# A change to a kernel

A Trainium2 kernel in raw Bass. Each change is traced through the code before it is run; then its result is given, and at the end why.

## The inputs

From the reference program:

~~~python
kernel_name = 'mk_adaln_d1_jaxref_r8_02bd31'
~~~

The reference program's inputs, by name, type and shape:

~~~text
L0_attn_x: float32 [8, 512, 128]
L0_attn_Wq: float32 [128, 128]
L0_attn_Wk: float32 [128, 128]
L0_attn_Wv: float32 [128, 256]
L0_attn_Wg: float32 [128, 256]
L0_attn_gk_w1: float32 [128, 16]
L0_attn_gk_w2: float32 [16, 128]
L0_attn_gk_b: float32 [128]
L0_attn_Wo: float32 [256, 128]
L0_attn_rms_w: float32 [64]
L0_ffn_router_w: float32 [8, 128]
L0_ffn_w1: float32 [8, 512, 128]
L0_ffn_w2: float32 [8, 128, 512]
L0_c: float32 [8, 128]
L0_wmod: float32 [128, 768]
~~~

## The kernel

This version passes the check below. Parts that the changes do not touch are left out, as marked.

~~~python
from contextlib import ExitStack
import numpy as np
import concourse.bass as bass
from concourse import mybir
F32 = mybir.dt.float32
F32R = mybir.dt.float32r
I32, U32 = mybir.dt.int32, mybir.dt.uint32
ALU = mybir.AluOpType
ACT = mybir.ActivationFunctionType
AX = mybir.AxisListType
P = 128
B, T, D = 8, 512, 128
H, HK, HV = 4, 32, 64
DK, DV = H * HK, H * HV
LR = 16
C = T // P
SUB = 32
NS = P // SUB
E, HID = 8, 512
KH = HID // P
HB = 2
KB = KH // HB
EPS = 1e-5
GATE_NORM = 16.0
MODS = 6
N = B * T
TOP = 2
BT = 256
BH = BT // P
REG = N + BT
SPARE = E * REG
ROWS = SPARE + BT
RING = 4
NBLK = (TOP * N + E * (BT - 1)) // BT
TURN = 8
EARLY = B - 2
EB = 16
LATE = NBLK - EB
assert EB % TURN == 0 and EB * BT <= TOP * T * EARLY - E * (BT - 1) + BT - 1
TURNS = (LATE - 2) // TURN
HELD = 5
CLASSES = 3
VE = CLASSES * E
SNAPS = sorted({EARLY - 1, B - 3, B - 2, B - 1})
CLOSED = [(TOP * T * (B - 2 + k) + E * (BT - 1)) // BT for k in range(CLASSES - 1)]
WARM = (12, 0)
RW = D + 2
KW = NS * (P + SUB)
LW = P + E
def build_program(nc, x, cT, wmod, wq, wk, wvg, gk_w1, gk_w2, gk_b, wo, rms_w, rwT, w1T, w2T, out):
    rows_dram = nc.dram_tensor("expert_rows", (ROWS, RW), F32, kind="Internal").ap()
    y_dram = nc.dram_tensor("expert_out", (TOP * N, D), F32, kind="Internal").ap()
    gate_dram = nc.dram_tensor("gate_rows", (1, B * 2 * D), F32, kind="Internal").ap()
    with ExitStack() as ctx:
        def sb(name, shape, dt=F32):
            return ctx.enter_context(nc.sbuf_tensor(name, shape, dt))
        def bank(name):
            return ctx.enter_context(nc.psum_tensor(name, [P, 512], F32))
        def sem(name):
            return ctx.enter_context(nc.semaphore(name))
# ... lines 61 to 64 left out
        X = sb("X", [P, B, C, D])
# ... lines 66 to 71 left out
        XR = [sb(f"XR{r}", [P, BH, RW]) for r in range(RING)]
# ... lines 73 to 76 left out
        G = [sb(f"G{u}", [P, KH, BT]) for u in range(2)]
        YS = [sb(f"YS{r}", [P, BH, D]) for r in range(TURN)]
        a_ctx = ExitStack()
        def sa(name, shape, dt=F32):
            return a_ctx.enter_context(nc.sbuf_tensor(name, shape, dt))
        CT = sa("CT", [P, B])
# ... lines 83 to 88 left out
        RmsW = sa("RmsW", [P, 1])
        Causal = sa("Causal", [P, P])
        Earlier = sa("Earlier", [P, P])
        Ones = sa("Ones", [P, P])
        HeadMask = sa("HeadMask", [P, H, HV])
        IotaE = sa("IotaE", [P, E])
        EpsC = sa("EpsC", [P, 1])
        Place = sa("Place", [P, B, TOP, C], I32)
        RegE = sa("RegE", [P, E])
        Jn = sa("Jn", [P, NBLK])
        SC = sa("SC", [P, 4, B])
        SilC = sa("SilC", [P, B])
        Cols = sa("Cols", [P, 4, B])
        WoB = sa("WoB", [P, 2, D])
        St6 = sa("St6", [P, 2, C, 6])
        Pad = sa("Pad", [P, 1])
        MV = sa("MV", [P, 2, C, 2])
        LnV, Rstd = sa("LnV", [P, 2, C]), sa("Rstd", [P, 2, C])
        Nmr = sa("Nmr", [P, C])
        Xh = sa("Xh", [P, C, D])
        HT = sa("HT", [P, T])
        H2T = sa("H2T", [P, T])
        Rl, Ln1 = sa("Rl", [P, T]), sa("Ln1", [P, T])
        Cum = sa("Cum", [P, C, NS, SUB])
        Dif = sa("Dif", [P, T])
        EK, EQ = sa("EK", [P, T]), sa("EQ", [P, T])
        Fx, Fe = sa("Fx", [P, C, NS, NS]), sa("Fe", [P, C, NS, NS])
        Fst = sa("Fst", [P, C, NS])
        Decay = sa("Decay", [P, C])
        KT = sa("KT", [P, C, KW])
        KE = sa("KE", [P, C - 1, NS, SUB])
        QE = sa("QE", [P, T])
        QB = sa("QB", [P, H, T])
        QS = sa("QS", [P, C - 1, NS, SUB])
        VG = sa("VG", [P, C, DV])
        Sg = [sa(f"Sg{u}", [P, C, DV]) for u in range(2)]
        KEt = sa("KEt", [P, 3, P])
        PT = [sa(f"PT{i}", [P, H, P]) for i in range(2)]
        S = [sa(f"S{c}", [P, DV]) for c in range(3)]
        Stmp = sa("Stmp", [P, 2, DV])
        Sgn = Stmp[0:B].rearrange("p a v -> p (a v)").rearrange("p (j d) -> p j d", j=4)
        O = sa("O", [P, C, DV])
        Ms = sa("Ms", [P, 2, C * H])
        OT = sa("OT", [P, 2, T])
# ... lines 133 to 136 left out
        H2 = sa("H2", [P, C, D])
        HR = [sa(f"HR{u}", [P, TOP, C, RW]) for u in range(2)]
# ... lines 139 to 161 left out
        Y = sb("Y", [P, B, TOP, C, D])
# ... lines 163 to 174 left out
        CNT = C * E
        def is_early(j):
            return isinstance(j, int) and j < EB
        def slot_of(j, r):
            return j if is_early(j) else r
        def slot_free(eng, j, r, turn):
            if not is_early(j):
                wait(eng, f"ysc{r}", (turn - EB // TURN + 1) * (16 * BH))
        def bank_x(j, r):
            return ((psK, psS1) if is_early(j) else (psK, psT))[r % 2]
        def bank_h(j, r):
            return (pjA, pjB) if is_early(j) or r % 2 else (psS0, psS1)
        def bank_y(j, r):
            return psD if is_early(j) or r % 2 else psO
        names = ("c_in wmod_in gl_in proj_in attn_in w1_in w2_in xin0 xin1 xin2 ident_a ident const hmask count0 "
                 "silu_act silu_dve cols_ps cols rows_all_ps rows_all rows_ab rows_mul rows_fin gate_row gate "
                 "wgl_ps wgl neg_b wo_fin bn1 mv1 lnv1 rstd1 nmr xhat1 xT1 hT gl_ps relu gl_sb ex1 ln1 cum dif fd "
                 "expk expq fx q_ps k_ps vg_ps vg sg khat koff ke qe qblk qs ket_ps ket ds_ps dt_ps s_st s_tmp "
                 "sc_ps pt o_ps sq o_sb ms lnms rms onrm oT_ps oT wo_b at_ps x2 bn2 mv2 lnv2 rstd2 xhat2 xT2 h2T "
                 "lg_ps row_h row_id top at sel2 sel carry count pos_ps slot place2 slotu sh ex sum w01 scat0 scat1 held "
                 "w_lo steps table0 cnt_ps cnt_sb table tab_row tab_e pad_at padrow pads "
                 "xt_ps xt_hi xt_lo w1_b h_ps gelu y_ps ys ids xblk0 xblk1 xblk2 xblk3 "
                 "ysc0 ysc1 ysc2 ysc3 ysc4 ysc5 ysc6 ysc7 ysc8 ysum ygb yfin out_dma ").split()
        names += [f"y_in{b}" for b in range(B)]
        s = {n: sem(n) for n in names}
        def wait(eng, name, value):
            if isinstance(value, int) and value <= 0:
                return
            eng.wait_ge(s[name], value)
        block = ctx.enter_context(nc.Block())
        def last(b):
            return b == B - 1
        def part(piece, which):
            return lambda b, u: piece(b, u, which)
        def pipeline(eng, order, turns, drain, extra, **piece):
            steps = [(word.split(":")[0], int(word.split(":")[1])) for word in order.split()]
            assert sorted(n for n, k in steps) == sorted(piece)
            rest = []
            for t in range(-max(k for n, k in steps), B - min(k for n, k in steps)):
                for name, k in steps:
                    if 0 <= t + k < B:
                        if t < turns:
                            piece[name](t + k, (t + k) % 2)
                        else:
                            rest.append((name, t + k))
            done = [word.split(":") for word in drain.split() if ":" in word]
            assert sorted(rest) == sorted((name, int(b)) for name, b in done)
            for word in drain.split():
                if ":" in word:
                    name, b = word.split(":")
                    piece[name](int(b), int(b) % 2)
                else:
                    extra(word)
        def block_pipeline(a, b, c):
            def step(j, r, turn, rest):
                if rest >= 2:
                    a(j + 2, (r + 2) % TURN, turn + (r + 2) // TURN)
                if rest >= 1:
                    b(j + 1, (r + 1) % TURN, turn + (r + 1) // TURN)
                c(j, r, turn)
            def early(word):
                if word == "fill":
                    a(0, 0, 0)
                    a(1, 1, 0)
                    b(0, 0, 0)
                    return
                first, _, end = word.partition("-")
                for j in range(int(first), int(end or first) + 1):
                    step(j, j % TURN, j // TURN, 2)
            return step, early
        def run_blocks(eng, step, then=lambda j: None):
            with eng.Fori(0, TURNS) as i:
                for r in range(TURN):
                    step(i * TURN + (EB + r), r, i + EB // TURN, 2)
            for j in range(EB + TURNS * TURN, NBLK):
                step(j, j % TURN, j // TURN, NBLK - 1 - j)
                then(j)
        def nothing(j, r, turn):
            pass
# ... lines 254 to 278 left out
            def first_row(j):
                return sp.value_load(Tab[0:1, 0, j:j + 1] if isinstance(j, int) else Tab[0:1, 0, bass.ds(j, 1)], min_val=0, max_val=SPARE)
            def load(at, r):
                sp.dma_start(XR[r][:], rows_dram[bass.ds(at, BT), :].rearrange("(j p) d -> p j d", p=P)).then_inc(s[f"xblk{r}"], 16)
            def next_load(j, r):
                wait(sp, "xt_ps", j + (1 - RING))
                wait(sp, "ids", j + (1 - RING))
                load(first_row(j), r)
# ... lines 287 to 303 left out
            def results(blocks):
                for r in range(TURN):
                    sp.wait_ge(s[f"ysc{r}"], 16 * BH * (1 + sum(j % TURN == r for j in range(EB, blocks))))
                sp.wait_ge(s[f"ysc{TURN}"], 16 * BH * (EB - TURN))
            yv = y_dram.rearrange("(b p n) d -> p b (n d)", p=P, b=B)
            def fetch(b):
                sp.dma_start(Y[:, b, :, :, :].rearrange("p k c d -> p (k c d)"), yv[:, b, :]).then_inc(s[f"y_in{b}"], 16)
            ov = out.rearrange("b (c p) d -> p b c d", p=P)
            def store(b):
                sp.wait_ge(s["yfin"], b + 1)
                sp.dma_start(ov[:, b, :, :], X[:, b, :, :]).then_inc(s["out_dma"], 16)
# ... lines 315 to 365 left out
            def carry_wait():
                nc.gpsimd.tensor_tensor(PadP[:], IdRw[:, 0:1], IdRw[:, 0:1], ALU.mult).then_inc(s["held"], 1)
# ... lines 368 to 379 left out
            def c(j, r, turn):
                wait(pool, "held", j + B - 1 if isinstance(j, int) and j < HELD else j + B)
                wait(pool, "ys", j * BH + BH)
                carry_wait()
                to = slot_of(j, r)
                for half in range(BH):
                    nc.gpsimd.indirect_dma_start(
                        y_dram, bass.IndirectOffsetOnAxis(ap=Ids[to][:, half, 0:1], axis=0), YS[to][:, half, :], None,
                        bounds_check=TOP * N - 1, oob_is_err=False).then_inc(s[f"ysc{min(to, TURN)}"], 16)
# ... lines 389 to 392 left out
        def _(act):
            loaded = []
            def table(name):
                if loaded != [name]:
                    loaded[:] = [name]
                    nc.scalar.preload_act_table_set(name)
            LOG, SILU, GELU = "natural_log_exp_and_others", "silu_and_others", "gelu_and_others"
# ... lines 400 to 402 left out
            act.wait_ge(s["silu_act"], 1)
            nc.scalar.activation(SC[:, 1, :], SC[:, 0, :], ACT.Exp, scale=-1.0).then_inc(s["silu_act"], 1)
            act.wait_ge(s["silu_act"], 2)
            nc.scalar.activation(SC[:, 2, :], SC[:, 1, :], ACT.Ln, bias=1.0).then_inc(s["silu_act"], 1)
            act.wait_ge(s["silu_dve"], 1)
            nc.scalar.activation(SC[:, 3, :], SC[:, 3, :], ACT.Exp).then_inc(s["silu_act"], 1)
            def setup():
                act.wait_ge(s["cols_ps"], 1)
                for j in range(4):
                    nc.scalar.activation(Cols[:, j, :], bSetup[:, j * B:(j + 1) * B], ACT.Identity, bias=float(j % 2)).then_inc(s["cols"], 1)
                act.wait_ge(s["rows_all_ps"], 1)
                nc.scalar.copy(Wmod[0:B, 0:2 * D], bRows[0:B, 0:2 * D]).then_inc(s["rows_all"], 1)
                act.wait_ge(s["wgl_ps"], 1)
                nc.scalar.copy(Wgl[:], bWgl[:, 0:DK]).then_inc(s["wgl"], 1)
            def root(b, k, mv, lnv, out):
                table(LOG)
                if b == 0:
                    act.wait_ge(s["const"], 1)
                wait(act, mv, C * b + C)
                nc.scalar.activation(LnV[:, k, :], MV[:, k, :, 1], ACT.Ln, bias=EpsC[:]).then_inc(s[lnv], 1)
                wait(act, lnv, b + 1)
                nc.scalar.activation(Rstd[:, k, :], LnV[:, k, :], ACT.Exp, scale=-0.5).then_inc(s[out], 1)
            def r1(b, u):
                root(b, 0, "mv1", "lnv1", "rstd1")
            def r2(b, u):
                root(b, 1, "mv2", "lnv2", "rstd2")
            def n1(b, u):
                wait(act, "nmr", b + 1)
                wait(act, "xT1", b)
                for c in range(C):
                    ins = nc.scalar.activation(Xh[:, c, :], X[:, b, c, :], ACT.Identity, scale=Rstd[:, 0, c:c + 1], bias=Nmr[:, c:c + 1])
                ins.then_inc(s["xhat1"], 1)
                if b == 0:
                    setup()
            def ht(b, u):
                if b == 0:
                    act.wait_ge(s["cols"], 4)
                wait(act, "xT1", b + 1)
                wait(act, "gl_ps", b)
                wait(act, "q_ps", b)
                wait(act, "k_ps", b)
                wait(act, "vg_ps", C * b)
                nc.scalar.activation(HT[:], bXT[:], ACT.Identity, scale=Cols[:, 1, b:b + 1],
                                     bias=Cols[:, 0, b:b + 1]).then_inc(s["hT"], 1)
            def rl(b, u):
                wait(act, "gl_ps", b + 1)
                wait(act, "cum", C * b)
                wait(act, "neg_b", 1)
                nc.scalar.activation(Rl[:], bGl[:], ACT.Relu, bias=NegGb[:], scale=-1.0).then_inc(s["relu"], 1)
            def ab(b, u):
                wait(act, "gl_ps", b + 1)
                wait(act, "cum", C * b)
                nc.scalar.activation(Ln1[:], bGl[:], ACT.Abs, bias=Gb[:]).then_inc(s["gl_sb"], 1)
            def ex(b, u):
                table(LOG)
                wait(act, "gl_sb", b + 1)
                nc.scalar.activation(Ln1[:], Ln1[:], ACT.Exp, scale=-1.0).then_inc(s["ex1"], 1)
            def ln(b, u):
                table(LOG)
                wait(act, "ex1", b + 1)
                nc.scalar.activation(Ln1[:], Ln1[:], ACT.Ln, bias=1.0).then_inc(s["ln1"], 1)
            def ek(b, u):
                table(LOG)
                wait(act, "dif", b + 1)
                wait(act, "khat", b)
                nc.scalar.activation(EK[:], Dif[:], ACT.Exp, scale=1.0 / GATE_NORM).then_inc(s["expk"], 1)
            def eq(b, u):
                table(LOG)
                wait(act, "dif", b + 1)
                wait(act, "qe", b)
                nc.scalar.activation(EQ[:], Dif[:], ACT.Exp, scale=-1.0 / GATE_NORM).then_inc(s["expq"], 1)
            def fx(b, u):
                table(LOG)
                wait(act, "fd", 2 * b + 2)
                wait(act, "koff", 3 * b)
                wait(act, "ke", b)
                wait(act, "qs", b)
                wait(act, "s_st", 3 * b)
                nc.scalar.activation(Fe[:], Fx[:], ACT.Exp, scale=1.0 / GATE_NORM).then_inc(s["fx"], 1)
                nc.scalar.activation(Fst[:], Cum[:, :, :, SUB // 2 - 1], ACT.Exp, scale=-1.0 / GATE_NORM).then_inc(s["fx"], 1)
                nc.scalar.activation(Decay[:], Cum[:, :, NS - 1, SUB - 1], ACT.Exp, scale=-1.0 / GATE_NORM).then_inc(s["fx"], 1)
            def qb(b, u):
                wait(act, "qe", b + 1)
                wait(act, "sc_ps", C * b)
                for h in range(H):
                    nc.scalar.activation(QB[:, h, :], QE[:], ACT.Copy, scale=HeadMask[:, h, 0:1]).then_inc(s["qblk"], 1)
            def vg(b, u, c):
                wait(act, "vg_ps", C * b + c + 1)
                wait(act, "o_ps", C * (b - 1) + c + 1)
                wait(act, "ds_ps" if c < 2 else "dt_ps", b if c < 3 else 0)
                nc.scalar.copy(VG[:, c, :], bV[c][:, 0:DV]).then_inc(s["vg"], 1)
            def sg(b, u, c):
                table(SILU)
                wait(act, "vg_ps", C * b + c + 1)
                wait(act, "o_sb", 2 * (b - 2) + c // 2 + 1)
                nc.scalar.activation(Sg[u][:, c, :], bV[c][:, DV:], ACT.Silu).then_inc(s["sg"], 1)
            def kev(b, u):
                wait(act, "ket_ps", b + 1)
                wait(act, "ds_ps", b)
                wait(act, "dt_ps", b)
                nc.scalar.copy(KEt[:], bKet[:, 0:3 * P].rearrange("p (c k) -> p c k", c=3)).then_inc(s["ket"], 1)
            def sq(b, u, half):
                wait(act, "o_ps", C * b + 2 * half + 2)
                wait(act, "ms", b)
                if b == 0:
                    act.wait_ge(s["gate_row"], 16)
                nc.scalar.activation(Sq[:, 2 * half:2 * half + 2, :], bO[half][:].rearrange("p (c v) -> p c v", c=2),
                                     ACT.Square).then_inc(s["sq"], 1)
            def rm(b, u):
                table(LOG)
                wait(act, "ms", b + 1)
                nc.scalar.activation(Ms[:, 1, :], Ms[:, 0, :], ACT.Ln, scale=1.0 / HV, bias=EpsC[:]).then_inc(s["lnms"], 1)
                wait(act, "lnms", b + 1)
                nc.scalar.activation(Ms[:, 1, :], Ms[:, 1, :], ACT.Exp, scale=-0.5).then_inc(s["rms"], 1)
            def ot(b, u, j):
                wait(act, "oT_ps", 2 * b + j + 1)
                wait(act, "at_ps", b)
                nc.scalar.copy(OT[:, j, :], bOT[j][:]).then_inc(s["oT"], 1)
            def h2t(b, u):
                wait(act, "xT2", b + 1)
                wait(act, "lg_ps", 2 * b)
                nc.scalar.activation(H2T[:], bH2T[:], ACT.Identity, scale=Cols[:, 3, b:b + 1],
                                     bias=Cols[:, 2, b:b + 1]).then_inc(s["h2T"], 1)
            def be(b, u, j):
                wait(act, "lg_ps", 2 * b + j + 1)
                if j == 0:
                    wait(act, f"scat{u}", (b - u) * (16 * TOP * C // 2))
                h2 = bLg[j][:, 0:2 * LW].rearrange("p (o c w) -> p o c w", o=1, c=2)[:, :, :, 0:D].to_broadcast([P, TOP, 2, D])
                nc.scalar.copy(HR[u][:, :, 2 * j:2 * j + 2, 0:D], h2).then_inc(s["row_h"], 1)
                if j == 1:
                    nc.scalar.copy(HR[u][:, :, :, D:D + 1].rearrange("p k c o -> p k (c o)").bitcast(I32), Place[:, b, :, :]).then_inc(s["row_id"], 1)
            def sex(b, u):
                table(LOG)
                wait(act, "sh", b + 1)
                wait(act, "w01", b)
                nc.scalar.activation(Ex[:], Sh[:], ACT.Exp).then_inc(s["ex"], 1)
            def b(j, r, turn):
                for n in range(HB):
                    k = slice(n * KB, (n + 1) * KB)
                    table(GELU)
                    wait(act, "h_ps", j * HB + (n + 1))
                    if n == 0:
                        wait(act, "y_ps", j - 1)
                    nc.scalar.activation(G[r % 2][:, k, :], bank_h(j, r)[n][:].rearrange("p (k t) -> p k t", k=KB),
                                         ACT.Gelu).then_inc(s["gelu"], 1)
            def a(j, r, turn):
                wait(act, "xt_ps", j + 1)
                wait(act, "h_ps", j * HB - HB)
                nc.scalar.copy(XThi[r % 2][:], bank_x(j, r)[:, 0:BT]).then_inc(s["xt_hi"], 1)
            def c(j, r, turn):
                wait(act, "y_ps", j + 1)
                slot_free(act, j, r, turn)
                wait(act, "ids", j + 1)
                to = slot_of(j, r)
                y = bank_y(j, r)[:, 0:BT].rearrange("p (h d) -> p h d", h=BH)
                for half in range(BH):
                    nc.scalar.activation(YS[to][:, half, :], y[:, half, :], ACT.Copy,
                                         scale=Ids[to][:, half, 1:2].bitcast(F32)).then_inc(s["ys"], 1)
            step, early_blocks = block_pipeline(a, b, c)
            def weights(j):
                act.wait_ge(s["tab_e"], 1)
                at = act.value_load(Tab[0:1, 1, j:j + 1], min_val=0, max_val=E - 1)
                nc.scalar.copy(W1b[j][:], W1[:, bass.ds(at, 1), :, :].rearrange("p o a n -> p (o a) n")).then_inc(s["w1_b"], 1)
            def early(word):
                if word in ("weights0", "weights1"):
                    weights(int(word[-1]))
                elif word == "fill_a":
                    a(0, 0, 0)
                    a(1, 1, 0)
                elif word == "fill_b":
                    b(0, 0, 0)
                else:
                    early_blocks(word)
            pipeline(act, (
                "ek:0 rm:-1 vg1:0 eq:0 sg0:0 ot0:-1 ot1:-1 kev:0 qb:0 sg1:0 vg2:0 sg2:0 sg3:0 ht:1 r2:-1 r1:2 "
                "ab:1 rl:1 ex:1 ln:1 h2t:-1 vg3:0 be0:-1 be1:-1 sq0:0 n1:2 sq1:0 vg0:1 fx:1 sex:-1"),
                     B - 1, (
                "ek:7 rm:6 vg1:7 eq:7 sg0:7 ot0:6 ot1:6 kev:7 qb:7 sg1:7 vg2:7 sg2:7 sg3:7 r2:6 weights0 h2t:6 "
                "vg3:7 weights1 be0:6 be1:6 sq0:7 sq1:7 fill_a sex:6 rm:7 fill_b 0 1 ot0:7 ot1:7 2 r2:7 3 4 "
                "h2t:7 5 be0:7 be1:7 sex:7 6-15"), early,
                     r1=r1, n1=n1, ht=ht, rl=rl, ab=ab, ex=ex, ln=ln, ek=ek, eq=eq, fx=fx, qb=qb, kev=kev,
                     vg0=part(vg, 0), vg1=part(vg, 1), vg2=part(vg, 2), vg3=part(vg, 3),
                     sg0=part(sg, 0), sg1=part(sg, 1), sg2=part(sg, 2), sg3=part(sg, 3),
                     sq0=part(sq, 0), sq1=part(sq, 1), rm=rm, ot0=part(ot, 0), ot1=part(ot, 1),
                     r2=r2, h2t=h2t, be0=part(be, 0), be1=part(be, 1), sex=sex)
            run_blocks(act, step)
        @block.vector
        def _(dve):
            v = nc.vector
            dve.wait_ge(s["silu_act"], 3)
            v.scalar_tensor_tensor(SC[:, 3, :], CT[:], 0.0, SC[:, 2, :], ALU.min, ALU.subtract).then_inc(s["silu_dve"], 1)
            dve.wait_ge(s["silu_act"], 4)
            v.tensor_tensor(SilC[:], CT[:], SC[:, 3, :], ALU.mult).then_inc(s["silu_dve"], 1)
            dve.wait_ge(s["silu_dve"], 2)
            def setup():
                v.memset(HeadMask[:], 0.0).then_inc(s["hmask"], 1)
                dve.wait_ge(s["hmask"], 1)
                for h in range(H):
                    v.memset(HeadMask[h * HK:(h + 1) * HK, h, :], 1.0).then_inc(s["hmask"], 1)
                dve.wait_ge(s["gl_in"], 48)
                v.tensor_scalar(NegGb[:], Gb[:], -1.0, None, ALU.mult).then_inc(s["neg_b"], 1)
                dve.wait_ge(s["rows_all"], 1)
                gates, sg, ab = RowsAll, Sgn[:, 0:2, :], Sgn[:, 2:4, :]
                v.tensor_scalar(sg, gates, 0.0, 2.0, ALU.is_ge, ALU.mult).then_inc(s["rows_ab"], 1)
                v.tensor_scalar(ab, gates, -1.0, None, ALU.mult).then_inc(s["rows_ab"], 1)
                dve.wait_ge(s["rows_ab"], 2)
                v.scalar_tensor_tensor(ab, gates, 0.25, ab, ALU.max, ALU.max).then_inc(s["rows_mul"], 1)
                dve.wait_ge(s["rows_mul"], 1)
                v.scalar_tensor_tensor(gates, sg, -1.0, ab, ALU.add, ALU.mult).then_inc(s["rows_fin"], 1)
                dve.wait_ge(s["const"], 11)
                v.tensor_copy(Count[0:1, :, C:], RegE[0:1, :].rearrange("p (e o) -> p e o", o=1)).then_inc(s["count0"], 1)
                dve.wait_ge(s["hmask"], 1 + H)
                dve.wait_ge(s["count0"], 1)
            def low(n):
                dve.wait_ge(s["w1_in"], 16)
                e = slice(2 * n, 2 * n + 2)
                v.tensor_copy(W1[:, e, 0, :], W1[:, e, 1, :].bitcast(F32)).then_inc(s["w_lo"], 1)
                dve.wait_ge(s["w_lo"], 2 * n + 1)
                v.tensor_tensor(W1[:, e, 1, :], W1[:, e, 1, :].bitcast(F32), W1[:, e, 0, :].bitcast(F32), ALU.subtract).then_inc(s["w_lo"], 1)
            def stats(b, k, bn, mv):
                for c in range(C):
                    v.bn_stats(St6[:, k, c, :], X[:, b, c, :]).then_inc(s[bn], 1)
                wait(dve, bn, C * b + C)
                v.memset(Pad[:], 0.0)
                for c in range(C):
                    v.bn_aggr(MV[:, k, c, :], St6[:, k, c, :]).then_inc(s[mv], 1)
            def st1(b, u):
                dve.wait_ge(s[f"xin{b}" if b < 2 else "xin2"], 16)
                stats(b, 0, "bn1", "mv1")
            def nb(b, u):
                wait(dve, "rstd1", b + 1)
                wait(dve, "xhat1", b)
                v.scalar_tensor_tensor(Nmr[:], MV[:, 0, :, 0], -1.0, Rstd[:, 0, :], ALU.mult, ALU.mult).then_inc(s["nmr"], 1)
                if b == 0:
                    setup()
            def st2(b, u):
                wait(dve, "x2", b + 1)
                v.memset(Pad[:], 0.0)
                stats(b, 1, "bn2", "mv2")
            def n2(b, u):
                wait(dve, "rstd2", b + 1)
                wait(dve, "xT2", b)
                for c in range(C):
                    v.tensor_scalar(H2[:, c, :], X[:, b, c, :], MV[:, 1, c, 0:1], Rstd[:, 1, c:c + 1],
                                    ALU.subtract, ALU.mult).then_inc(s["xhat2"], 1)
            def scan(b, u):
                wait(dve, "ln1", b + 1)
                wait(dve, "relu", b + 1)
                wait(dve, "fx", 3 * b)
                for c in range(C):
                    t = slice(c * P, (c + 1) * P)
                    v.tensor_tensor_scan(Cum[:, c, :, :].rearrange("p i s -> p (i s)"), Ln1[:, t], Rl[:, t], 0.0,
                                         ALU.add, ALU.add).then_inc(s["cum"], 1)
                if 0 < b <= 4:
                    low(b - 1)
            ref = Cum[:, :, :, SUB // 2 - 1:SUB // 2]
            def dif(b, u):
                wait(dve, "cum", C * b + C)
                wait(dve, "expk", b)
                wait(dve, "expq", b)
                v.tensor_tensor(Dif[:].rearrange("p (n s) -> p n s", s=SUB), Cum[:].rearrange("p c i s -> p (c i) s"),
                                ref.rearrange("p c i o -> p (c i) o").to_broadcast([P, C * NS, SUB]), ALU.subtract).then_inc(s["dif"], 1)
            def fd(b, u):
                wait(dve, "cum", C * b + C)
                wait(dve, "fx", 3 * b)
                src = ref.rearrange("p c i o -> p c (i o)")
                v.tensor_tensor(Fx[:, :, 0:3, :], src.rearrange("p c (o i) -> p c o i", o=1).to_broadcast([P, C, 3, NS]),
                                ref[:, :, 1:NS, :].to_broadcast([P, C, 3, NS]), ALU.subtract).then_inc(s["fd"], 1)
                v.tensor_tensor(Fx[:, :, 3, :], src, Cum[:, :, NS - 1, SUB - 1:SUB].to_broadcast([P, C, NS]), ALU.subtract).then_inc(s["fd"], 1)
            kdiag = KT[:].rearrange("p c (i w) -> p c i w", w=P + SUB)[:, :, :, 0:SUB]
            def khat(b, u):
                wait(dve, "k_ps", b + 1)
                wait(dve, "expk", b + 1)
                wait(dve, "sc_ps", C * b)
                v.tensor_tensor(kdiag, bK[:].rearrange("p (c i s) -> p c i s", c=C, i=NS),
                                EK[:].rearrange("p (c i s) -> p c i s", c=C, i=NS), ALU.mult).then_inc(s["khat"], 1)
            def kt(b, u):
                wait(dve, "khat", b + 1)
                wait(dve, "fx", 3 * b + 1)
                for i in range(1, NS):
                    v.tensor_tensor(KT[:, :, i * P:i * P + i * SUB].rearrange("p c (j s) -> p c j s", s=SUB), kdiag[:, :, 0:i, :],
                                    Fe[:, :, i - 1, 0:i].rearrange("p c (j o) -> p c j o", o=1).to_broadcast([P, C, i, SUB]),
                                    ALU.mult).then_inc(s["koff"], 1)
            def ke(b, u):
                wait(dve, "khat", b + 1)
                wait(dve, "fx", 3 * b + 1)
                wait(dve, "ket_ps", b)
                v.tensor_tensor(KE[:], kdiag[:, 0:C - 1], Fe[:, 0:C - 1, NS - 1, :].rearrange("p c (j o) -> p c j o", o=1).to_broadcast([P, C - 1, NS, SUB]),
                                ALU.mult).then_inc(s["ke"], 1)
            def qe(b, u):
                wait(dve, "wo_fin", 1)
                wait(dve, "q_ps", b + 1)
                wait(dve, "expq", b + 1)
                wait(dve, "qblk", H * b)
                v.scalar_tensor_tensor(QE[:], bQ[:], float(HK ** -0.5), EQ[:], ALU.mult, ALU.mult).then_inc(s["qe"], 1)
            def qs(b, u):
                wait(dve, "qe", b + 1)
                wait(dve, "fx", 3 * b + 2)
                wait(dve, "o_ps", C * b)
                v.tensor_tensor(QS[:], QE[:, P:].rearrange("p (c i s) -> p c i s", c=C - 1, i=NS),
                                Fst[:, 1:, :].rearrange("p c (i o) -> p c i o", o=1).to_broadcast([P, C - 1, NS, SUB]),
                                ALU.mult).then_inc(s["qs"], 1)
            hm = HeadMask[:].rearrange("p h v -> p (h v)")
            cm = Causal[:].rearrange("p (o t) -> p o t", o=1).to_broadcast([P, H, P])
            def mk(b, u, c):
                wait(dve, "sc_ps", C * b + c + 1)
                wait(dve, "o_ps", C * b + c - 1)
                v.tensor_tensor(PT[c % 2][:], bSc[c][:].rearrange("p (h t) -> p h t", h=H), cm,
                                ALU.mult).then_inc(s["pt"], 1)
            def sta(b, u):
                wait(dve, "ds_ps", b + 1)
                wait(dve, "dt_ps", b + 1)
                wait(dve, "o_ps", C * b - 2)
                v.tensor_tensor(S[0][:], bDs[:, 0:DV], hm, ALU.mult).then_inc(s["s_st"], 1)
                for c in (1, 2):
                    v.tensor_tensor(Stmp[:, c - 1, :], bDs[:, DV:2 * DV] if c == 1 else bDt[:, 0:DV], hm,
                                    ALU.mult).then_inc(s["s_tmp"], 1)
            def stb(b, u):
                wait(dve, "fx", 3 * b + 3)
                wait(dve, "o_ps", C * b)
                for c in (1, 2):
                    wait(dve, "s_tmp", 2 * b + c)
                    wait(dve, "s_st", 3 * b + c)
                    v.scalar_tensor_tensor(S[c][:], S[c - 1][:], Decay[:, c:c + 1], Stmp[:, c - 1, :],
                                           ALU.mult, ALU.add).then_inc(s["s_st"], 1)
            def gt(b, u, half):
                wait(dve, "sq", 2 * b + half + 1)
                wait(dve, "sg", C * b + 2 * half + 2)
                wait(dve, "oT_ps", 2 * b)
                c = slice(2 * half, 2 * half + 2)
                v.tensor_tensor(O[:, c, :], bO[half][:].rearrange("p (c v) -> p c v", c=2), Sg[u][:, c, :], ALU.mult).then_inc(s["o_sb"], 1)
            def ms(b, u):
                wait(dve, "sq", 2 * b + 2)
                v.tensor_reduce(Ms[:, 0, :], Sq[:].rearrange("p c (h v) -> p (c h) v", h=H), axis=AX.X, op=ALU.add).then_inc(s["ms"], 1)
            def on(b, u):
                wait(dve, "o_sb", 2 * b + 2)
                wait(dve, "rms", b + 1)
                v.tensor_tensor(O[:].rearrange("p c (h v) -> p (c h) v", h=H), O[:].rearrange("p c (h v) -> p (c h) v", h=H),
                                Ms[:, 1, :].rearrange("p (n o) -> p n o", o=1).to_broadcast([P, C * H, HV]), ALU.mult).then_inc(s["onrm"], 1)
            def wob(b, u):
                wait(dve, "wo_fin", 1)
                wait(dve, "gate", 16)
                wait(dve, "at_ps", b)
                v.tensor_tensor(WoB[:], Wo[:], Gate[:, b, 0, :].rearrange("p (o d) -> p o d", o=1).to_broadcast([P, 2, D]),
                                ALU.mult).then_inc(s["wo_b"], 1)
            def x2(b, u):
                wait(dve, "at_ps", b + 1)
                v.tensor_tensor(X[:, b, :, :], bPr[:].rearrange("p (c d) -> p c d", c=C), X[:, b, :, :], ALU.add).then_inc(s["x2"], 1)
# ... lines 751 to 770 left out
            def rs(b, u):
                wait(dve, "top", C * b + C)
                wait(dve, "ex", b)
                v.tensor_tensor(Sh[:], Top[:], Top[:, :, 0:1].to_broadcast([P, C, E]), ALU.subtract).then_inc(s["sh"], 1)
# ... lines 775 to 804 left out
            def link(ins):
                chain[0] += 1
                ins.then_inc(s["table"], 1)
                dve.wait_ge(s["table"], chain[0])
            def early_table():
                dve.wait_ge(s["xT1"], B)
# ... lines 811 to 841 left out
            def took_blocks():
                took, before = NbE[:, 3, :], NbE[:, 4, :]
                steps()
                link(v.tensor_scalar(took, NbE[:, 2, :], float(EB), None, ALU.min))
                link(v.tensor_tensor(before, NbE[:, 2, :], NbE[:, 1, :], ALU.subtract))
                link(v.tensor_scalar(before, before, float(EB), None, ALU.min))
                link(v.tensor_tensor(took, took, before, ALU.subtract))
            def late_counts():
                dve.wait_ge(s["sc_ps"], C * B)
                above, many, ends = Ve[:, 0, :], Ve[:, 1, :], Ve[:, 2, :]
                link(v.tensor_scalar(CnI[:, 0, :], Cn[:].rearrange("p k e -> p (k e)"), float(BT - 1), None, ALU.add))
# ... lines 853 to 860 left out
            def over_late(a):
                return a.rearrange("p (o v) -> p o v", o=1).to_broadcast([P, LATE, VE])
            def late_experts():
                jn = Jn[:, 0:LATE].rearrange("p (j o) -> p j o", o=1).to_broadcast([P, LATE, VE])
                link(v.tensor_tensor(Le[:, 0, :, :], over_late(Ve[:, 2, :]), jn, ALU.is_le))
                link(v.tensor_tensor(Le[:, 1, :, :], Le[:, 0, :, :], over_late(Step[:, 1, :]), ALU.mult))
                link(v.tensor_reduce(Bl[:, 0, :], Le[:, 1, :, :], axis=AX.X, op=ALU.add))
                v.tensor_copy(Tab[:, 1, EB:], Bl[:, 0, :]).then_inc(s["tab_e"], 1)
            def late_rows():
                link(v.tensor_tensor(Le[:, 0, :, :], Le[:, 0, :, :], over_late(Ve[:, 3, :]), ALU.mult))
                link(v.tensor_reduce(Bl[:, 1, :], Le[:, 0, :, :], axis=AX.X, op=ALU.add))
                link(v.tensor_scalar(Bl[:, 2, :], Jn[:, 0:LATE], float(BT), Ve[:, 0, 0:1], ALU.mult, ALU.add))
                link(v.tensor_tensor(Bl[:, 3, :], Bl[:, 1, :], Bl[:, 2, :], ALU.add))
                v.tensor_scalar(Tab[:, 0, EB:], Bl[:, 3, :], float(SPARE), None, ALU.min).then_inc(s["tab_row"], 1)
                dve.wait_ge(s["tab_e"], 2)
            def a(j, r, turn):
# ... lines 877 to 884 left out
                wait(dve, "xt_hi", j + 1)
                v.tensor_tensor(XTlo[r % 2][:], bank_x(j, r)[:, 0:BT], XThi[r % 2][:].bitcast(F32), ALU.subtract).then_inc(s["xt_lo"], 1)
            step, early_blocks = block_pipeline(a, nothing, nothing)
            def early(word):
                if word == "table":
                    early_table()
                elif word == "table1":
                    early_rows()
                elif word == "took":
                    took_blocks()
                elif word == "table2":
                    late_counts()
                elif word == "table3":
                    late_experts()
                elif word == "table4":
                    late_rows()
                else:
                    early_blocks(word)
            pipeline(dve, (
                "qe:0 qs:0 st1:2 kt:0 x2:-1 st2:-1 mk0:0 sta:0 mk1:0 n2:-1 stb:0 wob:0 mk2:0 nb:2 scan:1 fd:1 "
                "mk3:0 gt0:0 ra:-1 dif:1 rs:-1 gt1:0 ms:0 rd:-1 rc:-1 khat:1 on:0 ke:1"),
                     B - 1, (
                "qe:7 qs:7 kt:7 table x2:6 st2:6 mk0:7 sta:7 mk1:7 n2:6 stb:7 wob:7 mk2:7 table1 mk3:7 gt0:7 "
                "ra:6 rs:6 gt1:7 ms:7 fill rd:6 0 on:7 rc:6 1 took 2 x2:7 st2:7 3 n2:7 4 5 ra:7 rs:7 6 rc:7 rd:7 "
                "7 table2 8 table3 9 table4 10-15"), early,
                     st1=st1, nb=nb, scan=scan, dif=dif, fd=fd, khat=khat, kt=kt, ke=ke, qe=qe, qs=qs,
                     mk0=part(mk, 0), mk1=part(mk, 1), mk2=part(mk, 2), mk3=part(mk, 3), sta=sta, stb=stb,
                     gt0=part(gt, 0), gt1=part(gt, 1), ms=ms, on=on, wob=wob, x2=x2, st2=st2, n2=n2,
                     ra=ra, rs=rs, rc=rc, rd=rd)
            def combine(b):
                dve.wait_ge(s[f"y_in{b}"], 16)
                v.tensor_tensor(Y[:, b, 0, :, :], Y[:, b, 0, :, :], Y[:, b, 1, :, :], ALU.add).then_inc(s["ysum"], 1)
                dve.wait_ge(s["ysum"], b + 1)
                gb = Gate[:, b, 1, :].rearrange("p (o d) -> p o d", o=1).to_broadcast([P, C, D])
                v.tensor_tensor(Y[:, b, 0, :, :], Y[:, b, 0, :, :], gb, ALU.mult).then_inc(s["ygb"], 1)
                dve.wait_ge(s["ygb"], b + 1)
                v.tensor_tensor(X[:, b, :, :], Y[:, b, 0, :, :], X[:, b, :, :], ALU.add).then_inc(s["yfin"], 1)
            def then(j):
                if 0 <= j - (NBLK - 5) < 5:
                    combine(j - (NBLK - 5))
            run_blocks(dve, step, then)
            for b in range(5, B):
                combine(b)
        @block.tensor
        def _(pe):
            mm = nc.tensor.matmul
            def warm(n):
                for i in range(n):
                    mm(bWarm[:, 0:P], Id, Id, start=True, stop=True)
# ... lines 934 to 946 left out
            def T1(b, u):
                wait(pe, "ket", b)
                wait(pe, "xhat1", b + 1)
                for c in range(C):
                    ins = nc.tensor.transpose(bXT[:, c * P:(c + 1) * P], Xh[:, c, :], Id)
                ins.then_inc(s["xT1"], 1)
            def gl(b, u):
                wait(pe, "pt", C * b - 3)
                if b == 0:
                    pe.wait_ge(s["cols"], 4)
                    pe.wait_ge(s["rows_all"], 1)
                    pe.wait_ge(s["wgl"], 1)
                wait(pe, "hT", b + 1)
                mm(bGl[:], Wgl[:], HT[:], start=True, stop=True).then_inc(s["gl_ps"], 1)
            def q(b, u):
                wait(pe, "relu", b + 1)
                wait(pe, "gl_sb", b + 1)
                pe.wait_ge(s["proj_in"], 48)
                wait(pe, "hT", b + 1)
                mm(bQ[:], Wq[:], HT[:], start=True, stop=True).then_inc(s["q_ps"], 1)
            def k(b, u):
                if b > 0:
                    wait(pe, "pt", C * (b - 1) + 3)
                wait(pe, "row_h", 2 * b - 3)
                wait(pe, "at", C * (b - 2) + 2)
                pe.wait_ge(s["proj_in"], 48)
                wait(pe, "hT", b + 1)
                mm(bK[:], Wk[:], HT[:], start=True, stop=True).then_inc(s["k_ps"], 1)
            def vp(b, u, c):
# ... lines 976 to 978 left out
                elif c == 1:
                    wait(pe, "sq", 2 * b - 1)
                    wait(pe, "o_sb", 2 * b - 1)
                elif c == 2:
                    wait(pe, "pt", C * b - 2)
                else:
                    wait(pe, "vg", C * b + 1)
# ... lines 986 to 989 left out
            def ket(b, u):
                wait(pe, "hT", b + 1)
                wait(pe, "sq", 2 * b)
                wait(pe, "o_sb", 2 * b)
                wait(pe, "ke", b + 1)
                for c in range(C - 1):
                    ins = nc.tensor.transpose(bKet[:, c * P:(c + 1) * P], KE[:, c, :, :].rearrange("p i s -> p (i s)"), Id)
                ins.then_inc(s["ket_ps"], 1)
            def score(b, u, c):
                if c == 0:
                    wait(pe, "qe", b + 1)
                elif c == 1:
                    wait(pe, "vg", C * b + 3)
                    wait(pe, "sg", C * b + 3)
                elif c == 2:
                    wait(pe, "khat", b + 1)
                    wait(pe, "x2", b)
                else:
                    wait(pe, "s_tmp", 2 * b + 2)
# ... lines 1009 to 1011 left out
                for i in range(NS):
                    t0 = c * P + i * SUB
                    ins = mm(ps[:, :, i, :], KT[:, c, i * P:(i + 1) * P], QB[:, :, t0:t0 + SUB], start=True, stop=True)
                ins.then_inc(s["sc_ps"], 1)
            def ds(b, u):
                wait(pe, "oT", 2 * b - 1)
                wait(pe, "ket", b + 1)
                wait(pe, "vg", C * b + 2)
                for c in range(2):
                    ins = mm(bDs[:, c * DV:(c + 1) * DV], KEt[:, c, :], VG[:, c, :], start=True, stop=True)
                ins.then_inc(s["ds_ps"], 1)
            def dt(b, u):
                wait(pe, "pt", C * b)
                wait(pe, "ket", b + 1)
                wait(pe, "vg", C * b + 3)
                mm(bDt[:, 0:DV], KEt[:, 2, :], VG[:, 2, :], start=True, stop=True).then_inc(s["dt_ps"], 1)
            def carried(b, u, c):
                if c == 2:
                    wait(pe, "hT", min(b + 2, B))
                    wait(pe, "ket", b + 1)
                wait(pe, "qs", b + 1)
                wait(pe, "s_st", 3 * b + c)
                mm(bO[c // 2][:, c % 2 * DV:(c % 2 + 1) * DV], QS[:, c - 1, :, :].rearrange("p i s -> p (i s)"), S[c - 1][:],
                   start=(c < 3), stop=False, skip_group_check=True)
            def within(b, u, c):
                if c == 0:
                    wait(pe, "vg", C * b + 2)
                    wait(pe, "sg", C * b + 2)
                wait(pe, "pt", C * b + c + 1)
                wait(pe, "vg", C * b + c + 1)
                for h in range(H):
                    o = bO[c // 2][:, c % 2 * DV + h * HV:c % 2 * DV + (h + 1) * HV]
                    ins = mm(o, PT[c % 2][:, h, :], VG[:, c, h * HV:(h + 1) * HV],
                             start=(c == 0), stop=(c == 0 or h == H - 1), skip_group_check=True)
                ins.then_inc(s["o_ps"], 1)
            def to(b, u, j):
                if j == 0:
# ... lines 1049 to 1051 left out
                else:
                    wait(pe, "khat", min(b + 2, B))
                    wait(pe, "row_h", 2 * b - 1)
                    wait(pe, "at", C * b - 2)
                wait(pe, "onrm", b + 1)
                for c in range(C):
                    ins = nc.tensor.transpose(bOT[j][:, c * P:(c + 1) * P], O[:, c, j * P:(j + 1) * P], Id)
                ins.then_inc(s["oT_ps"], 1)
            def pr(b, u):
                wait(pe, "oT", 2 * b + 2)
                wait(pe, "wo_b", b + 1)
                wait(pe, "oT", 2 * b + 2)
                for c in range(C):
                    for j in range(2):
                        ins = mm(bPr[:, c * P:(c + 1) * P], OT[:, j, c * P:(c + 1) * P], WoB[:, j, :],
                                 start=(j == 0), stop=(j == 1))
                ins.then_inc(s["at_ps"], 1)
            def th2(b, u):
                wait(pe, "oT", 2 * b + 1)
                wait(pe, "s_tmp", 2 * min(b + 2, B) - 1)
                wait(pe, "xhat2", C * b + C)
                for c in range(C):
                    ins = nc.tensor.transpose(bH2T[:, c * P:(c + 1) * P], H2[:, c, :], Id)
                ins.then_inc(s["xT2"], 1)
            def lb(b, u, j):
                if j == 0:
                    wait(pe, "pt", min(C * b + 7, C * B))
                    wait(pe, "x2", b + 1)
                else:
                    wait(pe, "h2T", b + 1)
                wait(pe, "attn_in", 64)
                wait(pe, "h2T", b + 1)
                for c in range(2):
                    t = (2 * j + c) * P
                    ins = mm(bLg[j][:, c * LW:(c + 1) * LW], H2T[:, t:t + P], IdRw[:], start=True, stop=True)
                ins.then_inc(s["lg_ps"], 1)
            def pos(b, u):
                wait(pe, "row_h", 2 * b + 2)
                wait(pe, "at", C * b + C)
                wait(pe, "count", b + 1)
                if b in SNAPS:
                    mm(bPos[:, CNT:CNT + E], Ones[:], Count[:, :, C], start=True, stop=True).then_inc(s["cnt_ps"], 1)
                mm(bPos[:, 0:C * E], Earlier[:], Sel[:, :, 1:], start=True, stop=False)
                mm(bPos[:, 0:C * E], Ones[:], Count[:, :, 0:C], start=False, stop=True).then_inc(s["pos_ps"], 1)
            def expert(j):
                at = Tab[0:1, 1, j:j + 1] if isinstance(j, int) else Tab[0:1, 1, bass.ds(j, 1)]
                return pe.value_load(at, min_val=0, max_val=E - 1)
            def a(j, r, turn):
                wait(pe, f"xblk{r % RING}", turn * (16 * TURN // RING) + 16 * (r // RING + 1))
                wait(pe, "xt_lo", j - 1)
                for half in range(BH):
                    ins = nc.tensor.transpose(bank_x(j, r)[:, half * P:(half + 1) * P], XR[r % RING][:, half, 0:D], Id)
                ins.then_inc(s["xt_ps"], 1)
# ... lines 1105 to 1131 left out
            def early(word):
                if word == "fill":
                    pe.wait_ge(s["tab_e"], 1)
                    pe.wait_ge(s["w2_in"], 16)
                    pe.wait_ge(s["pt"], C * B)
                    pe.wait_ge(s["vg"], C * B)
                    pe.wait_ge(s["sg"], C * B)
                    pe.wait_ge(s["sq"], 2 * B - 1)
                    pe.wait_ge(s["o_sb"], 2 * B - 1)
                    pe.wait_ge(s["s_tmp"], 2 * B)
                    warm(8)
# ... lines 1143 to 1160 left out
            pe.wait_ge(s["tab_e"], 2)
            pe.wait_ge(s["x2"], B)
            pe.wait_ge(s["oT"], 2 * B)
            pe.wait_ge(s["row_h"], 2 * B)
            run_blocks(pe, step)
_INS = ["x", "cT", "wmod", "wq", "wk", "wvg", "gk_w1", "gk_w2", "gk_b", "wo", "rms_w", "rwT", "w1T", "w2T"]
def kernel(**inputs):
# ... lines 1168 to 1188 left out
    for name in _INS:
        a = np.ascontiguousarray(laid[name])
        arrays[f"in_{name}"] = a
        args.append(nc.dram_tensor(f"in_{name}", a.shape, mybir.dt.from_np(a.dtype), kind="ExternalInput").ap())
    args.append(nc.dram_tensor("out", (B, T, D), F32, kind="ExternalOutput").ap())
# ... lines 1194 to 1197 left out
~~~

## The check

Each version is built for the chip and then run in the instruction-level simulator with its race detector on. The run must end, and the outputs must be finite and agree with the reference within bounds. A version can fail by a data race, a semaphore race, a deadlock, NaN or inf, wrong values, a read of memory that it has not written, or a refusal by the build. The simulator fills memory that was never written with NaN and refuses most reads of bytes that still belong to an earlier tile.

## Change 1, to the kernel above

~~~diff
--- before.py
+++ after.py
@@ -104,7 +104,7 @@
         Pad = sa("Pad", [P, 1])
         MV = sa("MV", [P, 2, C, 2])
         LnV, Rstd = sa("LnV", [P, 2, C]), sa("Rstd", [P, 2, C])
-        Nmr = sa("Nmr", [P, C])
+        Nmr = sa("Nmr", [P, 2, C])
         Xh = sa("Xh", [P, C, D])
         HT = sa("HT", [P, T])
         H2T = sa("H2T", [P, T])
@@ -190,7 +190,7 @@
                  "silu_act silu_dve cols_ps cols rows_all_ps rows_all rows_ab rows_mul rows_fin gate_row gate "
                  "wgl_ps wgl neg_b wo_fin bn1 mv1 lnv1 rstd1 nmr xhat1 xT1 hT gl_ps relu gl_sb ex1 ln1 cum dif fd "
                  "expk expq fx q_ps k_ps vg_ps vg sg khat koff ke qe qblk qs ket_ps ket ds_ps dt_ps s_st s_tmp "
-                 "sc_ps pt o_ps sq o_sb ms lnms rms onrm oT_ps oT wo_b at_ps x2 bn2 mv2 lnv2 rstd2 xhat2 xT2 h2T "
+                 "sc_ps pt o_ps sq o_sb ms lnms rms onrm oT_ps oT wo_b at_ps x2 bn2 mv2 lnv2 rstd2 nmr2 xhat2 xT2 h2T "
                  "lg_ps row_h row_id top at sel2 sel carry count pos_ps slot place2 slotu sh ex sum w01 scat0 scat1 held "
                  "w_lo steps table0 cnt_ps cnt_sb table tab_row tab_e pad_at padrow pads "
                  "xt_ps xt_hi xt_lo w1_b h_ps gelu y_ps ys ids xblk0 xblk1 xblk2 xblk3 "
@@ -430,10 +430,16 @@
                 wait(act, "nmr", b + 1)
                 wait(act, "xT1", b)
                 for c in range(C):
-                    ins = nc.scalar.activation(Xh[:, c, :], X[:, b, c, :], ACT.Identity, scale=Rstd[:, 0, c:c + 1], bias=Nmr[:, c:c + 1])
+                    ins = nc.scalar.activation(Xh[:, c, :], X[:, b, c, :], ACT.Identity, scale=Rstd[:, 0, c:c + 1], bias=Nmr[:, 0, c:c + 1])
                 ins.then_inc(s["xhat1"], 1)
                 if b == 0:
                     setup()
+            def n2(b, u):
+                wait(act, "nmr2", b + 1)
+                wait(act, "xT2", b)
+                for c in range(C):
+                    ins = nc.scalar.activation(H2[:, c, :], X[:, b, c, :], ACT.Identity, scale=Rstd[:, 1, c:c + 1], bias=Nmr[:, 1, c:c + 1])
+                ins.then_inc(s["xhat2"], 1)
             def ht(b, u):
                 if b == 0:
                     act.wait_ge(s["cols"], 4)
@@ -575,12 +581,12 @@
                     early_blocks(word)
             pipeline(act, (
                 "ek:0 rm:-1 vg1:0 eq:0 sg0:0 ot0:-1 ot1:-1 kev:0 qb:0 sg1:0 vg2:0 sg2:0 sg3:0 ht:1 r2:-1 r1:2 "
-                "ab:1 rl:1 ex:1 ln:1 h2t:-1 vg3:0 be0:-1 be1:-1 sq0:0 n1:2 sq1:0 vg0:1 fx:1 sex:-1"),
+                "n2:-1 ab:1 rl:1 ex:1 ln:1 h2t:-1 vg3:0 be0:-1 be1:-1 sq0:0 n1:2 sq1:0 vg0:1 fx:1 sex:-1"),
                      B - 1, (
-                "ek:7 rm:6 vg1:7 eq:7 sg0:7 ot0:6 ot1:6 kev:7 qb:7 sg1:7 vg2:7 sg2:7 sg3:7 r2:6 weights0 h2t:6 "
-                "vg3:7 weights1 be0:6 be1:6 sq0:7 sq1:7 fill_a sex:6 rm:7 fill_b 0 1 ot0:7 ot1:7 2 r2:7 3 4 "
+                "ek:7 rm:6 vg1:7 eq:7 sg0:7 ot0:6 ot1:6 kev:7 qb:7 sg1:7 vg2:7 sg2:7 sg3:7 r2:6 n2:6 weights0 h2t:6 "
+                "vg3:7 weights1 be0:6 be1:6 sq0:7 sq1:7 fill_a sex:6 rm:7 fill_b 0 1 ot0:7 ot1:7 2 r2:7 n2:7 3 4 "
                 "h2t:7 5 be0:7 be1:7 sex:7 6-15"), early,
-                     r1=r1, n1=n1, ht=ht, rl=rl, ab=ab, ex=ex, ln=ln, ek=ek, eq=eq, fx=fx, qb=qb, kev=kev,
+                     r1=r1, n1=n1, n2=n2, ht=ht, rl=rl, ab=ab, ex=ex, ln=ln, ek=ek, eq=eq, fx=fx, qb=qb, kev=kev,
                      vg0=part(vg, 0), vg1=part(vg, 1), vg2=part(vg, 2), vg3=part(vg, 3),
                      sg0=part(sg, 0), sg1=part(sg, 1), sg2=part(sg, 2), sg3=part(sg, 3),
                      sq0=part(sq, 0), sq1=part(sq, 1), rm=rm, ot0=part(ot, 0), ot1=part(ot, 1),
@@ -632,19 +638,17 @@
             def nb(b, u):
                 wait(dve, "rstd1", b + 1)
                 wait(dve, "xhat1", b)
-                v.scalar_tensor_tensor(Nmr[:], MV[:, 0, :, 0], -1.0, Rstd[:, 0, :], ALU.mult, ALU.mult).then_inc(s["nmr"], 1)
+                v.scalar_tensor_tensor(Nmr[:, 0, :], MV[:, 0, :, 0], -1.0, Rstd[:, 0, :], ALU.mult, ALU.mult).then_inc(s["nmr"], 1)
                 if b == 0:
                     setup()
             def st2(b, u):
                 wait(dve, "x2", b + 1)
                 v.memset(Pad[:], 0.0)
                 stats(b, 1, "bn2", "mv2")
-            def n2(b, u):
+            def nb2(b, u):
                 wait(dve, "rstd2", b + 1)
-                wait(dve, "xT2", b)
-                for c in range(C):
-                    v.tensor_scalar(H2[:, c, :], X[:, b, c, :], MV[:, 1, c, 0:1], Rstd[:, 1, c:c + 1],
-                                    ALU.subtract, ALU.mult).then_inc(s["xhat2"], 1)
+                wait(dve, "xhat2", b)
+                v.scalar_tensor_tensor(Nmr[:, 1, :], MV[:, 1, :, 0], -1.0, Rstd[:, 1, :], ALU.mult, ALU.mult).then_inc(s["nmr2"], 1)
             def scan(b, u):
                 wait(dve, "ln1", b + 1)
                 wait(dve, "relu", b + 1)
@@ -901,15 +905,15 @@
                 else:
                     early_blocks(word)
             pipeline(dve, (
-                "qe:0 qs:0 st1:2 kt:0 x2:-1 st2:-1 mk0:0 sta:0 mk1:0 n2:-1 stb:0 wob:0 mk2:0 nb:2 scan:1 fd:1 "
+                "qe:0 qs:0 st1:2 kt:0 x2:-1 st2:-1 mk0:0 sta:0 mk1:0 nb2:-1 stb:0 wob:0 mk2:0 nb:2 scan:1 fd:1 "
                 "mk3:0 gt0:0 ra:-1 dif:1 rs:-1 gt1:0 ms:0 rd:-1 rc:-1 khat:1 on:0 ke:1"),
                      B - 1, (
-                "qe:7 qs:7 kt:7 table x2:6 st2:6 mk0:7 sta:7 mk1:7 n2:6 stb:7 wob:7 mk2:7 table1 mk3:7 gt0:7 "
-                "ra:6 rs:6 gt1:7 ms:7 fill rd:6 0 on:7 rc:6 1 took 2 x2:7 st2:7 3 n2:7 4 5 ra:7 rs:7 6 rc:7 rd:7 "
+                "qe:7 qs:7 kt:7 table x2:6 st2:6 mk0:7 sta:7 mk1:7 nb2:6 stb:7 wob:7 mk2:7 table1 mk3:7 gt0:7 "
+                "ra:6 rs:6 gt1:7 ms:7 fill rd:6 0 on:7 rc:6 1 took 2 x2:7 st2:7 nb2:7 3 4 5 ra:7 rs:7 6 rc:7 rd:7 "
                 "7 table2 8 table3 9 table4 10-15"), early,
                      st1=st1, nb=nb, scan=scan, dif=dif, fd=fd, khat=khat, kt=kt, ke=ke, qe=qe, qs=qs,
                      mk0=part(mk, 0), mk1=part(mk, 1), mk2=part(mk, 2), mk3=part(mk, 3), sta=sta, stb=stb,
-                     gt0=part(gt, 0), gt1=part(gt, 1), ms=ms, on=on, wob=wob, x2=x2, st2=st2, n2=n2,
+                     gt0=part(gt, 0), gt1=part(gt, 1), ms=ms, on=on, wob=wob, x2=x2, st2=st2, nb2=nb2,
                      ra=ra, rs=rs, rc=rc, rd=rd)
             def combine(b):
                 dve.wait_ge(s[f"y_in{b}"], 16)
@@ -1069,7 +1073,7 @@
             def th2(b, u):
                 wait(pe, "oT", 2 * b + 1)
                 wait(pe, "s_tmp", 2 * min(b + 2, B) - 1)
-                wait(pe, "xhat2", C * b + C)
+                wait(pe, "xhat2", b + 1)
                 for c in range(C):
                     ins = nc.tensor.transpose(bH2T[:, c * P:(c + 1) * P], H2[:, c, :], Id)
                 ins.then_inc(s["xT2"], 1)
~~~

### Trace

1. Hunks in order.
 - `Nmr` goes from `[P, C]` to `[P, 2, C]`.
 - The semaphore `nmr2` is added to `names`.
 - ACT: `n1` reads `Nmr[:, 0, c:c+1]`; a new `n2` writes `H2` from `X`, `Rstd[:, 1]` and `Nmr[:, 1]`, waits on `nmr2` and `xT2`, and increments `xhat2` once per batch.
 - ACT order: `n2:-1` is placed after `r1:2`; the drain gains `n2:6` and `n2:7`; the keyword is added.
 - DVE: `nb` writes `Nmr[:, 0, :]`; `n2` is replaced by `nb2`, which writes `Nmr[:, 1, :]`.
 - DVE order: `nb2` takes the places of `n2`, except that `nb2:7` stands ahead of block word 3, where `n2:7` stood behind it.
 - PE: `th2` waits `xhat2` at `b + 1`.

2. Space and names. `Nmr` grows from 16 to 32 bytes per partition, so no sum is needed. The lists hold 15+11+20+20+21+20+11+13+13 = 144 names, plus 8 `y_in`, so 152, and 153 with `nmr2`. The Trainium skill speaks of the 256 semaphores on the core, of which some are reserved. This likely closes.

3. Do the `pipeline` assertions hold? On ACT, `n2:-1` with `turns` = 7 runs batches 0 to 5 at t = 1 to 6. The rest is t = 7 (batch 6) and t = 8 (batch 7), and the drain lists `n2:6` and `n2:7`. The DVE drain lists `nb2:6` and `nb2:7`, with `nb2=nb2` passed. Both sorted comparisons match.

4. Semaphore counts. ACT `n2` has four activations and one `ins.then_inc(s["xhat2"], 1)` on the last, so `xhat2` is b+1 after batch b. `th2` waits 1, 2, ..., 8. Does the last increment cover the first three writes of `H2`? ScalarE is a strict FIFO by the skill's tensor-engine page, and these are same-engine activations of equal shape that run one after another. The increment is on an engine instruction, not a nop. `nb2` waits `xhat2` at b: 0 (skipped), then 1, up to 7. Printed users of `xhat2` are only these; each side has been rescaled. `nmr2` reaches b+1 in batch b, and only `nb2` raises it.

5. Operands of `nb2`. Output `Nmr[:, 1, :]` is `[P, 4]`, `MV[:, 1, :, 0]` is `[P, 4]` at step 2, `Rstd[:, 1, :]` is `[P, 4]`. All are SBUF and start at partition 0, so the two SBUF inputs share a quadrant. On ACT, `Nmr[:, 1, c:c+1]` and `Rstd[:, 1, c:c+1]` are `[P, 1]` pointers, legal as scale and bias. Identity is filler in every table set according to the skill's ScalarE page, so no wrong table can be active.

6. Are the inputs of `n2` ready? `Rstd[:, 1]` is written by `r2` on ACT itself, and a same-engine read would need a wait. `n2` waits `nmr2` at b+1; `nb2` raised it after `wait(dve, "rstd2", b + 1)`, which `r2` raised on completion. So the semaphore path covers it. `MV[:, 1]` reaches `nb2` by `mv2` through `root`'s `wait(act, mv, C * b + C)` and `rstd2`. `X[:, b]` is written by `x2`; `st2` waits `x2` before the statistics, and the path `bn2`, `mv2`, `rstd2`, `nmr2` carries it to ACT.

7. Overwrites. `H2` for batch b is written after `wait(act, "xT2", b)`, that is after `th2(b-1)` has read it. `Nmr[:, 1]` is rewritten after `xhat2` >= b, so after `n2(b-1)` has read it. `Rstd[:, 1]` is rewritten by `r2(b+1)`; `n2(b)` lies before it on the ACT queue, and `h2t(b)` between them waits `xT2`, which follows `xhat2` of batch b. `MV[:, 1]` is rewritten by `bn_aggr` of the next batch, behind the wait on that batch's `bn2`, whose increments are on DVE instructions later than the read in `nb2`. The final `X` write in `combine` follows the whole expert path, behind `h2t`.

8. Waits that leave with DVE `n2`: `xT2` at b. Does any later DVE work lose an order with PE's `th2(b-1)`? `nb2(b)` waits `rstd2` at b+1, raised by `r2(b)`, which follows `h2t(b-1)` on ACT, which waited `xT2` at b. The order survives. For PE, the old `xhat2` showed DVE progress through `mk1` and `sta`; in the steady order and for batch 6 the new one comes by `nmr2` from the same DVE place, so nothing is lost there.

9. Deadlock, steady trip t = 3. ACT: ..., `sg3(3)`, `ht(4)`, `r2(2)`, `r1(5)`, `n2(2)`, `ab(4)`, `rl(4)`. DVE: `qe(3)`, `qs(3)`, `st1(5)`, `kt(3)`, `x2(2)`, `st2(2)`, `mk0(3)`, `sta(3)`, `mk1(3)`, `nb2(2)`. ACT is now held until `mk0`, `sta` and `mk1` of batch 3 are done. What do these need from ACT? `score` c=0 waits `qe`; c=1 waits `vg` and `sg` at C*3+3, from `vg2(3)` and `sg2(3)`, earlier on ACT. `ds` needs `ket` 4, `vg` 14 and `oT` 5; `dt` needs `ket` and `vg` 15. All of these come from `kev`, `vg1`, `vg2`, `ot0`, before `n2(2)`. `r1(5)` needs `mv1` from `st1(5)`, earlier on DVE. No printed data wait closes a cycle.

10. Could the PE queue close one? `q(4)` waits `relu` 5 and `gl_sb` 5, which are now after `n2(2)`. If `q(4)` stood on PE before `score1(3)`, `ds(3)` or `dt(3)`, the engines would stop. The PE order string is among the omitted lines. What is printed: `gl(4)` waits `pt` at 13, i.e. `mk0(3)`, and `hT` 5 from `ht(4)`, which follows `sg3(3)`, while `score1`, `ds` and `dt` become ready at `sg2`, `kev` and `vg2`. A schedule with `q(4)` ahead of them would delay ready work, but the order itself cannot be confirmed. No failure is shown.

11. First and last trips. At t = 1 `n2(0)` skips `xT2` and waits `nmr2` 1; `nb2(0)` skips `xhat2`. In the drain, `n2:6` follows `r2:6`, and `nb2:6` follows `mk1:7`, whose needs (`vg2:7`, `sg2:7`, `kev:7`) are earlier on ACT. `n2:7` follows `r2:7` directly and `nb2:7` follows `st2:7` directly, so only `mv2`, `rstd2` and `nmr2` pass between them. `weights0` comes after `n2:6`, and `early_table` was already ahead of `st2:6`, on which `r2:6` waits.

12. Values. The result is rstd·x − mean·rstd, the same function as (x − mean)·rstd up to fp32 rounding, and ScalarE applies it as a fused multiply-add. The top-2 selection could in principle turn on a near tie, but the difference is of rounding size.

13. Weighing. No printed line yields a race, a wrong count or an illegal operand. The riskiest new access is the `n2` read of `Rstd[:, 1]` and `Nmr[:, 1]`, closed by `wait(act, "nmr2", b + 1)`. The residual risk is the PE order of step 10, a deadlock if it is unfavourable. The forecast is a pass.

Verdict before the run: it passes the check (chance of passing: 81 in 100).

### Result

The version passed the check.

## Why change 1 passed

A near version deadlocked:

~~~text
DeadlockException: Deadlock detected!
simulate(): machine quiescent with 7 timeline(s) still parked — deadlock:
  Core 0: DVE waits for ACT, ACT waits for DVE.
  The program has branches, so an instruction said to be still to come may never run.
  Core 0: DVE is stuck at I-4053 (TensorTensor, kernel.py:890): xt_hi (Sem220) is 5 and must be >= 6. ACT I-2261 (TensorCopy, kernel.py:557) would add 1, but comes 6 instructions after I-2254, where ACT is stuck; 25 more instructions would add to it.
[cut]
~~~

From that version to this one:

~~~diff
--- before.py
+++ after.py
@@ -910,5 +910,5 @@
                      B - 1, (
                 "qe:7 qs:7 kt:7 table x2:6 st2:6 mk0:7 sta:7 mk1:7 nb2:6 stb:7 wob:7 mk2:7 table1 mk3:7 gt0:7 "
-                "ra:6 rs:6 gt1:7 ms:7 fill rd:6 0 on:7 rc:6 1 took 2 x2:7 st2:7 3 nb2:7 4 5 ra:7 rs:7 6 rc:7 rd:7 "
+                "ra:6 rs:6 gt1:7 ms:7 fill rd:6 0 on:7 rc:6 1 took 2 x2:7 st2:7 nb2:7 3 4 5 ra:7 rs:7 6 rc:7 rd:7 "
                 "7 table2 8 table3 9 table4 10-15"), early,
                      st1=st1, nb=nb, scan=scan, dif=dif, fd=fd, khat=khat, kt=kt, ke=ke, qe=qe, qs=qs,
~~~

The tightest place is the end of the drain, where the new two-way exchange between ACT and DVE meets the early blocks. ACT's drain has `2 r2:7 n2:7 3`. `n2:7` holds ACT at `wait(act, "nmr2", b + 1)`, value 8, and only `nb2:7` on DVE raises that semaphore to 8.

Drain word 3 on each engine runs `a(j + 2, ...)`, that is a(5). DVE's a(5) executes `wait(dve, "xt_hi", j + 1)`, value 6. The sixth increment comes from ACT's a(5), which lies after `n2:7`. `fill_a` and words 0, 1 and 2 give only 5.

The near version had `st2:7 3 nb2:7` on DVE. DVE therefore stood at `xt_hi` 6 before it could raise `nmr2`, while ACT needed `nmr2` before it could raise `xt_hi`. The message shows this: "xt_hi (Sem220) is 5 and must be >= 6", with the ACT copy behind I-2254. That I-2254 belongs to `n2:7` is likely; the printed message does not name it.

This version has `st2:7 nb2:7 3`. `nb2:7` needs only `rstd2` 8 from `r2:7` and `xhat2` 7 from `n2:6`, both ahead of `n2:7` on ACT. The deciding rule comes from code and message: crossing waits must be ordered consistently on the two in-order queues.

The trace in hindsight. Step 11 decided it: "`nb2:7` follows `st2:7` directly" and "`n2:7` follows `r2:7` directly" is the ordering that keeps the exchange clear of block word 3. It did not spell out the `xt_hi` cycle that would arise if word 3 came first. Step 10 rested on a guess about the PE order string, which is left out. The pass settles in the simulator the deadlock doubt of steps 9 and 10, and step 12's doubt about near ties for the tested inputs; a chip run is not run.

To carry over. When work moves to another engine and adds a send-and-return pair of waits, place both halves in each engine's hand-written drain order and check every other semaphore those engines exchange between the two places, here `xt_hi` against `nmr2`.
